# A change to a kernel

A Trainium2 kernel in raw Bass. Each change is traced through the code before it is run; then its result is given, and at the end why.

## The reference

~~~python
import numpy as np
import jax
import jax.numpy as jnp
def _softmax(x, axis=-1):
    return jax.nn.softmax(x, axis=axis)
def _gelu(x):
    return jax.nn.gelu(x, approximate=True)
def _silu(x):
    return jax.nn.silu(x)
def _sigmoid(x):
    return jax.nn.sigmoid(x)
def _layernorm(x, axis=-1, eps=1e-05):
    m = jnp.mean(x, axis=axis, keepdims=True)
    v = jnp.var(x, axis=axis, keepdims=True)
    return (x - m) / jnp.sqrt(v + eps)
def _scatter_add(tgt, idx, src, axis=0):
    return tgt.at[idx].add(src)
def _segment_sum(src, seg, n):
    return jax.ops.segment_sum(src, seg, n)
kernel_name = 'mk_adj_preln_d1_adj_r2_d2340b'
def setup_inputs(seed: int=0):
    np.random.seed(seed)
    _w = jnp.asarray
    def _rec_inputs():
        import jax
        import jax.numpy as jnp
        _gk = jax.random.key(seed)
        x = -0.0005207 + 1.001 * jax.random.normal(jax.random.fold_in(_gk, 1), (8192, 128), jnp.float32)
        _a = jax.random.bernoulli(jax.random.fold_in(_gk, 2), 0.000244141, (8192, 8192))
        _a = jnp.logical_or(_a, jnp.swapaxes(_a, -1, -2))
        _a = jnp.logical_or(_a, jnp.eye(8192, dtype=bool))
        _af = _a.astype(jnp.float32)
        _af = _af * jax.random.uniform(jax.random.fold_in(_gk, 3), (8192, 8192), jnp.float32, 0.05, 1)
        adj = _af
        return (x, adj)
    x, adj = _rec_inputs()
    def _L0_gnn_setup():
        import jax, jax.numpy as jnp
        import numpy as np
        N = 4096
        D_IN = 128
        D_OUT = 128
        key = jax.random.key(seed)
        k1, k2, k3 = jax.random.split(key, 3)
        x = jax.random.normal(k1, (N, D_IN), dtype=jnp.float32)
        adj = jax.random.uniform(k2, (N, N), dtype=jnp.float32)
        W = jax.random.normal(k3, (D_OUT, D_IN), dtype=jnp.float32) * (1.0 / np.sqrt(D_IN))
        return {'x': x, 'adj': adj, 'W': W}
    _L0_gnn_all = _L0_gnn_setup()
    _L0_gnn_in = {k: v for k, v in _L0_gnn_all.items() if k in ('W',)}
    del _L0_gnn_all
    return {'x': x, 'adj': adj, 'L0_gnn_W': _L0_gnn_in['W']}
def reference(x, adj, L0_gnn_W):
    import jax
    import jax.numpy as jnp
    def _L0_gnn_ref(x, adj, W):
        import jax, jax.numpy as jnp
        import numpy as np
        N = 4096
        D_IN = 128
        D_OUT = 128
        A_hat = adj + jnp.eye(adj.shape[0], dtype=adj.dtype)
        d_inv_sqrt = jnp.sum(A_hat, axis=1) ** (-0.5)
        A_norm = d_inv_sqrt[:, None] * A_hat * d_inv_sqrt[None, :]
        support = x @ W.T
        out = A_norm @ support
        return jax.nn.relu(out)
    h = jnp.maximum(_layernorm(x, axis=-1), 0.0)
    x = x + _L0_gnn_ref(h, adj, L0_gnn_W)
    return x
_drawn_inputs = setup_inputs
def setup_inputs(seed=0):
    import zlib
    import numpy as np
    out = dict(_drawn_inputs(seed))
    spreads = {}
    factors = {}
    for name, (base, spread) in spreads.items():
        noise = np.random.default_rng([zlib.crc32(name.encode()), seed]).standard_normal(out[name].shape)
        drawn = base * np.exp(spread * noise) if base else spread * noise
        out[name] = jnp.asarray(drawn.astype(out[name].dtype))
    for name, factor in factors.items():
        out[name] = (out[name] * factor).astype(out[name].dtype)
    return out
~~~

## The kernel

This version passes the check below. Lines that stand in the diff are not repeated here, as marked.

~~~python
import concourse.bass as bass
from concourse import mybir
from contextlib import ExitStack
F32 = mybir.dt.float32
F32R = mybir.dt.float32r
ALU = mybir.AluOpType
ACT = mybir.ActivationFunctionType
AX = mybir.AxisListType
def gnn_kernel(nc: bass.Bass, x: bass.AP, adj: bass.AP, w: bass.AP, out: bass.AP):
    P = 128
    N, D = x.shape
    G = 512
    NB = N // G
    R = G // P
# ... lines 15 to 20 stand in the diff
    CHAIN_X = TX + 5
    CHAIN_D = 1 + R
    adj_v = adj.rearrange("(i r p) j -> i p r j", r=R, p=P)
    x_v = x.rearrange("(t p) f -> p t f", p=P)
    out_v = out.rearrange("(t p) f -> p t f", p=P)
    ctx = ExitStack()
    with ctx:
        def sb(name, shape, dt=F32):
            return ctx.enter_context(nc.sbuf_tensor(name, shape, dt))
        def pb(name, shape):
            return ctx.enter_context(nc.psum_tensor(name, shape, F32))
        def sem(name):
            return ctx.enter_context(nc.semaphore(name))
        ident = sb("ident", [P, P])
        w_sb = sb("w_sb", [D, D])
        wT = sb("wT", [D, D])
        support = sb("support", [P, NT, D])
        acc = sb("acc", [D, N])
# ... lines 39 to 45 stand in the diff
        total = sb("total", [P, R])
        power = sb("power", [P, TX])
        root = sb("root", [P, R])
        dinv = sb("dinv", [P, NT])
        stats = sb("stats", [P, NT, 6])
        mean2 = sb("mean2", [P, NT])
        gap = sb("gap", [P, NT])
        var = sb("var", [P, NT])
        rstd = sb("rstd", [P, NT])
        shift = sb("shift", [P, NT])
# ... lines 56 to 71 stand in the diff
        h_ok, hT_ps, hT_ok, sup_ps, sup_ok = sem("h_ok"), sem("hT_ps"), sem("hT_ok"), sem("sup_ps"), sem("sup_ok")
        row_done = sem("row_done")
        tp_done, hi_done, lo_done = sem("tp_done"), sem("hi_done"), sem("lo_done")
        used = sem("used")
        bank_free = sem("bank_free")
        degree_chain, s_ready = sem("degree_chain"), sem("s_ready")
        fin_ok, back_done, t_ok, y_ok, o_ok = sem("fin_ok"), sem("back_done"), sem("t_ok"), sem("y_ok"), sem("o_ok")
        ld_xin = [sem(f"ld_xin{i}") for i in range(2)]
        st_out = [sem(f"st_out{i}") for i in range(2)]
        passed = {e: sem(f"passed_{e}") for e in ("sp", "act", "dve", "pool")}
# ... lines 82 to 96 stand in the diff
                if chosen is not None:
                    chosen()
                return
            with eng.If(condition):
                then()
            if otherwise is not None:
# ... lines 103 to 166 stand in the diff
            pool.wait_ge(ident_ok, 1)
            nc.gpsimd.affine_select(out=ident[:], in_=ident[:], compare_op=ALU.not_equal, fill=1.0, base=0,
                                    pattern=[[-1, P]], channel_multiplier=1).then_inc(ident_ok, 1)
            nc.gpsimd.memset(power[:], -0.5).then_inc(ident_ok, 1)
            pool.wait_ge(ident_ok, 3)
            for q in range(XC):
                pool.wait_ge(var_ok, q + 1)
                ts = slice(q * TX, (q + 1) * TX)
                nc.gpsimd.tensor_tensor(rstd[:, ts], var[:, ts], power[:], ALU.pow).then_inc(rstd_ok, 1)
            with pool.Fori(0, NB) as k:
                pool.wait_ge(total_ok, k + 1)
# ... lines 178 to 203 stand in the diff
                finish(m, c)
            for c in range(2):
                pool.wait_ge(st_out[c], 16 * NB // 2)
        @block.tensor
        def _(pe):
            pe.sem_inc(used, 4)
            pe.wait_ge(ident_ok, 2)
            pe.wait_ge(ld_w, 16)
            nc.tensor.transpose(prod[0][:, :D], w_sb[:], ident[:]).then_inc(wT_ps, 1)
            def h_transpose(b, c):
                pe.wait_ge(h_ok, R * (b + 1))
                for r in range(R):
                    ins = nc.tensor.transpose(pre[0][:, r * P:(r + 1) * P], h[c][:, r, :], ident[:])
                ins.then_inc(hT_ps, 1)
            def h_product(b, c):
                pe.wait_ge(hT_ok, b + 1)
                for r in range(R):
                    ins = nc.tensor.matmul(pre[1][:, r * D:(r + 1) * D], hT[c][:, r * P:(r + 1) * P], wT[:],
                                           start=True, stop=True)
                ins.then_inc(sup_ps, 1)
            pe.wait_ge(wT_ok, 1)
            h_transpose(0, 0)
            h_product(0, 0)
            h_transpose(1, 1)
            with pe.Fori(0, NB // 2 - 1) as m:
                for c in (1, 0):
                    b = 2 * m + 2 - c
                    pe.wait_ge(sup_ok, b)
                    h_product(b, c)
# ... lines 233 to 257 stand in the diff
                    v = k * NB + g * VU + c
# ... lines 259 to 265 stand in the diff
                            else:
# ... lines 267 to 278 stand in the diff
                            rows_back(g * VU + c - 1)
            groups(pe, body)
# ... lines 281 to 289 stand in the diff
            def layernorm(b, c):
                act.wait_ge(stats_ok, b // (TX // R) + 1)
                for r in range(R):
                    t = b * R + r
                    nc.scalar.activation(h[c][:, r, :], support[:, bass.ds(t, 1), :].rearrange("p a f -> p (a f)"),
# ... lines 295 to 302 stand in the diff
                layernorm(c, c % 2)
                first_sums(0, c)
            with act.Fori(1, GROUPS) as g:
                for c in range(VU):
# ... lines 307 to 327 stand in the diff
                end = is_last(k) and step_end
                for c in range(VU):
                    s = g * VU + c
                    v = k * NB + s
                    for half in range(2):
                        q = 2 * v + half
                        act.wait_ge(used, q + 1)
# ... lines 335 to 351 stand in the diff
                relu(i)
        @block.vector
        def _(dve):
            for n in range(2):
                nc.vector.memset(acc[:, n * (N // 2):(n + 1) * (N // 2)], 0.0).then_inc(bank_free, 1)
            dve.wait_ge(wT_ps, 1)
            nc.vector.tensor_copy(wT[:], prod[0][:, :D]).then_inc(wT_ok, 1)
            for q in range(XC):
                dve.wait_ge(ld_x[q], 16)
                done = q * CHAIN_X
                with dve.Fori(q * TX, (q + 1) * TX) as t:
                    nc.vector.bn_stats(stats[:, bass.ds(t, 1), :].rearrange("p a s -> p (a s)"),
                                       support[:, bass.ds(t, 1), :].rearrange("p a f -> p (a f)")).then_inc(stats_chain, 1)
                dve.wait_ge(stats_chain, done + TX)
                ts = slice(q * TX, (q + 1) * TX)
                even, odd = stats[:, ts, 0:3], stats[:, ts, 3:6]
                nc.vector.tensor_tensor(mean2[:, ts], even[:, :, 1], odd[:, :, 1], ALU.add).then_inc(stats_chain, 1)
                nc.vector.tensor_tensor(gap[:, ts], even[:, :, 1], odd[:, :, 1], ALU.subtract).then_inc(stats_chain, 1)
                nc.vector.tensor_tensor(var[:, ts], even[:, :, 2], odd[:, :, 2], ALU.add).then_inc(stats_chain, 1)
                dve.wait_ge(stats_chain, done + TX + 2)
                nc.vector.scalar_tensor_tensor(out=gap[:, ts], in0=gap[:, ts], scalar=D / 4, in1=gap[:, ts],
                                               op0=ALU.mult, op1=ALU.mult).then_inc(stats_chain, 1)
                dve.wait_ge(stats_chain, done + TX + 4)
                nc.vector.tensor_tensor(var[:, ts], var[:, ts], gap[:, ts], ALU.add).then_inc(stats_chain, 1)
                dve.wait_ge(stats_chain, done + CHAIN_X)
                nc.vector.tensor_scalar(var[:, ts], var[:, ts], 1 / D, EPS, ALU.mult, ALU.add).then_inc(var_ok, 1)
                dve.wait_ge(rstd_ok, q + 1)
                nc.vector.scalar_tensor_tensor(out=shift[:, ts], in0=mean2[:, ts], scalar=-0.5, in1=rstd[:, ts],
                                               op0=ALU.mult, op1=ALU.mult).then_inc(stats_ok, 1)
            def hT_out(b, c):
                dve.wait_ge(hT_ps, b + 1)
                nc.vector.tensor_copy(hT[c][:], pre[0][:]).then_inc(hT_ok, 1)
            def support_out(b):
                dve.wait_ge(sup_ps, b + 1)
                nc.vector.tensor_copy(support[:, bass.ds(b * R, R), :].rearrange("p a f -> p (a f)"),
                                      pre[1][:]).then_inc(sup_ok, 1)
            hT_out(0, 0)
            with dve.Fori(0, NB // 2 - 1) as m:
                for c in (1, 0):
                    b = 2 * m + 2 - c
                    hT_out(b, c)
                    support_out(b - 1)
            hT_out(NB - 1, 1)
            support_out(NB - 2)
            support_out(NB - 1)
            def add_totals(i):
                nc.vector.tensor_reduce(total[:], part[:, bass.ds(i * R, R), :], AX.X, ALU.add).then_inc(degree_chain, 1)
                dve.wait_ge(degree_chain, i * CHAIN_D + 1)
                nc.vector.tensor_scalar(total[:], total[:], 1.0, None, ALU.add).then_inc(total_ok, 1)
            def scale_support(i, par):
                dve.wait_ge(root_ok, i + 1)
                nc.vector.tensor_copy(dinv[:, bass.ds(i * R, R)], root[:])
                for r in range(R):
                    nc.vector.tensor_scalar(s_hi[par][:, r, :],
                                            support[:, bass.ds(i * R + r, 1), :].rearrange("p a f -> p (a f)"),
                                            root[:, r:r + 1], None, ALU.mult).then_inc(degree_chain, 1)
                for r in range(R):
                    dve.wait_ge(degree_chain, i * CHAIN_D + 2 + r)
                    ins = nc.vector.scalar_tensor_tensor(
                        out=s_lo[par][:, r, :],
                        in0=support[:, bass.ds(i * R + r, 1), :].rearrange("p a f -> p (a f)"),
# ... lines 413 to 436 stand in the diff
                ins.then_inc(t_ok, 1)
# ... lines 438 to 446 stand in the diff
                    v = k * NB + g * VU + c
                    step_ends = step_end and not end and c == VU - 1
                    if step_ends:
# ... lines 450 to 468 stand in the diff
            combine(NB - 1)
_INS = ['x', 'adj', 'L0_gnn_W']
_OUTS = [((8192, 128), 'float32')]
def kernel(**inputs):
    import numpy as _np
    import concourse.bacc as _bacc
    from concourse import mybir as _mybir
    from concourse.bass_utils import run_bass_kernel_spmd as _run
    nc = _bacc.Bacc("TRN2", target_bir_lowering=False, num_devices=1)
    arrays, args = {}, []
    for name in _INS:
        a = _np.ascontiguousarray(inputs[name])
        arrays[f"in_{name}_dram"] = a
        args.append(nc.dram_tensor(f"in_{name}_dram", a.shape, _mybir.dt.from_np(a.dtype), kind="ExternalInput").ap())
    for i, (shape, dtype) in enumerate(_OUTS):
        dt = _mybir.dt.from_np(_np.dtype(dtype))
        args.append(nc.dram_tensor(f"out_{i}_dram", shape, dt, kind="ExternalOutput").ap())
    gnn_kernel(nc, *args)
    r = _run(nc, [arrays], core_ids=[0])
    got = tuple(r.results[0][f"out_{i}_dram"] for i in range(len(_OUTS)))
    return got[0]
~~~

## The check

Each version is built for the chip and then run in the instruction-level simulator with its race detector on. The run must end, and the outputs must be finite and agree with the reference within bounds. A version can fail by a data race, a semaphore race, a deadlock, NaN or inf, wrong values, a read of memory that it has not written, or a refusal by the build. The simulator fills memory that was never written with NaN and refuses most reads of bytes that still belong to an earlier tile.

## Change 1, to the kernel above

~~~diff
--- before.py
+++ after.py
@@ -15,6 +15,7 @@
     NT = N // P
     VU = 4
     GROUPS = NB // VU
+    KEPT = 2
     XC = 4
     TX = NT // XC
     EPS = 1e-5
@@ -39,7 +40,9 @@
         col = [sb(f"col{i}", [P, R, G]) for i in range(VU)]
         row = [sb(f"row{i}", [P, R, G]) for i in range(VU)]
         hi = [sb(f"hi{i}", [P, 2 * G], F32R) for i in range(4)]
-        lo = [sb(f"lo{i}", [P, 2 * G], F32R) for i in range(4)]
+        lo = [sb(f"lo{i}", [P, 2 * G], F32R) for i in range(2)]
+        diag = sb("diag", [P, R, G])
+        above = [sb(f"above{i}", [P, R, G]) for i in range(2)]
         s_hi = [sb(f"s_hi{i}", [P, R, D], F32R) for i in range(2)]
         s_lo = [sb(f"s_lo{i}", [P, R, D], F32R) for i in range(2)]
         part = sb("part", [P, NT, NB])
@@ -56,16 +59,17 @@
         h = [sb(f"h{i}", [P, R, D]) for i in range(2)]
         hT = [sb(f"hT{i}", [D, R * P]) for i in range(2)]
         unread = [h[0].rearrange("p r d -> p (r d)"), h[1].rearrange("p r d -> p (r d)"), hT[0], hT[1]]
-        fin = [sb(f"fin{i}", [D, G]) for i in range(2)]
-        y = [sb(f"y{i}", [P, R, D]) for i in range(2)]
-        xin = [sb(f"xin{i}", [P, R, D]) for i in range(2)]
-        o = [sb(f"o{i}", [P, R, D]) for i in range(2)]
+        fin = [row[0][:, i, :] for i in range(2)]
+        y = [row[0][:, 2 + i, :].rearrange("p (r d) -> p r d", d=D) for i in range(2)]
+        xin = [row[3][:, i, :].rearrange("p (r d) -> p r d", d=D) for i in range(2)]
+        o = [row[3][:, 2 + i, :].rearrange("p (r d) -> p r d", d=D) for i in range(2)]
         tp = [pb(f"tp{i}", [P, 2 * G]) for i in range(2)]
         prod = [pb(f"prod{i}", [P, G]) for i in range(2)]
         pre = [pb(f"pre{i}", [P, G]) for i in range(2)]
         ld_w, ident_ok, wT_ps, wT_ok = sem("ld_w"), sem("ident_ok"), sem("wT_ps"), sem("wT_ok")
         ld_x = [sem(f"ld_x{i}") for i in range(XC)]
         ld_col = [sem(f"ld_col{i}") for i in range(VU)]
+        ld_diag, ld_above = sem("ld_diag"), [sem(f"ld_above{i}") for i in range(2)]
         ld_row = [sem(f"ld_row{i}") for i in range(VU)]
         stats_chain, stats_ok = sem("stats_chain"), sem("stats_ok")
         var_ok, rstd_ok, total_ok, root_ok = sem("var_ok"), sem("rstd_ok"), sem("total_ok"), sem("root_ok")
@@ -82,15 +86,20 @@
         block = ctx.enter_context(nc.Block())
         def stand(eng, name):
             eng.sem_inc(passed[name], 1)
-        def later(k, g, c, ahead):
-            g, c = g + (c + ahead) // VU, (c + ahead) % VU
-            return (k + 1, g - GROUPS, c) if isinstance(g, int) and g >= GROUPS else (k, g, c)
+        def later(k, par, g, c):
+            g, c = g + (c + 1) // VU, (c + 1) % VU
+            return (k + 1, 1 - par, 0, c) if isinstance(g, int) and g == GROUPS else (k, par, g, c)
         def is_last(k):
             return isinstance(k, int) and k == NB - 1
         def target(k, g, c):
-            return (k + 1 + g * VU + c) & (NB - 1)
+            s = g * VU + c
+            if isinstance(s, int) and s < KEPT:
+                return (k - s) & (NB - 1) if isinstance(k, int) else (k + NB - s) & (NB - 1)
+            return (k + 1 + s - KEPT) & (NB - 1)
         def within(value, least, most):
             return value if isinstance(value, int) else value.with_bounds(min_val=least, max_val=most)
+        def leaving(n):
+            return NB - 1 - n if isinstance(n, int) and n < KEPT else n - KEPT
         def either(eng, condition, then, otherwise):
             if isinstance(condition, bool):
                 chosen = then if condition else otherwise
@@ -103,64 +112,99 @@
                 with eng.Else():
                     otherwise()
         def summed(k, g, c):
-            return not is_last(k) and g * VU + c < NB - 1 - k
-        def in_row_stream(k, g, c):
-            if is_last(k) or (isinstance(g, int) and g * VU + c == NB - 1):
+            s = g * VU + c
+            if is_last(k) or (isinstance(s, int) and s < KEPT):
                 return False
-            return k < ((g * VU + c + 1) & (NB - 1))
+            return s < NB - 1 - k + KEPT
+        def in_row_stream(k, s):
+            if is_last(k) or (isinstance(s, int) and s >= NB - 1 - KEPT):
+                return False
+            return k < s + 1
         def groups(eng, body):
+            def step(k, par):
+                body(k, par, 0, False)
+                with eng.Fori(1, GROUPS - 1) as g:
+                    body(k, par, g, False)
+                body(k, par, GROUPS - 1, True)
             with eng.Fori(0, NB // 2 - 1) as k2:
                 for par in range(2):
-                    k = k2 * 2 + par
-                    with eng.Fori(0, GROUPS - 1) as g:
-                        body(k, par, g, False)
-                    body(k, par, GROUPS - 1, True)
-            with eng.Fori(0, GROUPS - 1) as g:
-                body(NB - 2, 0, g, False)
-            body(NB - 2, 0, GROUPS - 1, True)
+                    step(k2 * 2 + par, par)
+            step(NB - 2, 0)
             for g in range(GROUPS):
                 body(NB - 1, 1, g, g == GROUPS - 1)
+        def visited(par, g, c):
+            if isinstance(g, int) and g == 0 and c < KEPT:
+                return diag if c == 0 else above[1 - par]
+            return col[c]
+        def wait_visited(eng, k, par, g, c):
+            if isinstance(g, int) and g == 0 and c < KEPT:
+                if c == 0:
+                    eng.wait_ge(ld_diag, 16 * (k + 1))
+                else:
+                    eng.wait_ge(ld_above[1 - par], 8 * (k - par) + 16)
+            elif c < KEPT:
+                eng.wait_ge(ld_col[c], 16 * ((GROUPS - 1) * k + g))
+            else:
+                eng.wait_ge(ld_col[c], 16 * (GROUPS * k + g + 1))
+        SIDE = {NB - 3: 0, NB - 2: 1}
+        def side_block(k, par, s):
+            if not isinstance(s, int) or s not in SIDE or is_last(k) or (s == NB - 2 and isinstance(k, int) and k == NB - 2):
+                return None
+            if s == NB - 3:
+                return diag, k + 1, ld_diag, 16 * (k + 2)
+            return above[1 - par], within(k + 2, 2, NB - 1), ld_above[1 - par], 8 * (k - par) + 32
         @block.sync
         def _(sp):
-            def load_row(i, j, c):
-                sp.dma_start(row[c][:], adj_v[bass.ds(i, 1), :, :, bass.ds(j * G, G)]
-                             .rearrange("a p r c -> (a p) r c")).then_inc(ld_row[c], 16)
-            def load_col(k, g, c):
-                i = target(k, g, c)
-                sp.dma_start(col[c][:], adj_v[bass.ds(i, 1), :, :, bass.ds(k * G, G)]
-                             .rearrange("a p r c -> (a p) r c")).then_inc(ld_col[c], 16)
+            def load(buffer, i, j, ready):
+                sp.dma_start(buffer[:], adj_v[bass.ds(i, 1), :, :, bass.ds(j * G, G)]
+                             .rearrange("a p r c -> (a p) r c")).then_inc(ready, 16)
             sp.dma_start(w_sb[:], w).then_inc(ld_w, 16)
             assert XC == VU
             for q in range(XC):
                 sp.dma_start(support[:, q * TX:(q + 1) * TX, :], x_v[:, q * TX:(q + 1) * TX, :]).then_inc(ld_x[q], 16)
-                load_row(0, q, q)
-            with sp.Fori(1, GROUPS) as g:
+                if q == 0:
+                    load(diag, 0, 0, ld_diag)
+                elif q == 1:
+                    load(above[0], 0, 1, ld_above[0])
+                else:
+                    load(row[q], 0, q, ld_row[q])
+            for c in range(2):
+                load(row[c], 0, VU + c, ld_row[c])
+            for c in range(2, VU):
+                sp.wait_ge(row_done, c + 1)
+                load(row[c], 0, VU + c, ld_row[c])
+            with sp.Fori(2, GROUPS) as g:
                 for c in range(VU):
                     sp.wait_ge(row_done, (g - 1) * VU + c + 1)
                     stand(sp, "sp")
-                    load_row(0, g * VU + c, c)
-            for c in range(VU):
-                load_col(0, 0, c)
-                sp.wait_ge(row_done, NB - VU + c + 1)
-                load_row(1, 1 + c, c)
-            def body(k, par, g, step_end):
-                end = is_last(k) and step_end
-                for c in range(VU):
-                    v = k * NB + g * VU + c
-                    if not end:
-                        sp.wait_ge(lo_done, 2 * v + 2)
+                    load(row[c], 0, g * VU + c, ld_row[c])
+            load(above[1], NB - 1, 0, ld_above[1])
+            def step(k, par):
+                for s in range(NB):
+                    g, c = divmod(s, VU)
+                    v = k * NB + s
+                    first = isinstance(k, int) and k == 0 and g == 0
+                    if not first:
+                        sp.wait_ge(lo_done, 2 * v - 2 * VU + 2)
                         stand(sp, "sp")
-                        load_col(*later(k, g, c, VU))
-                        kr, gr, _ = later(k, g, c, VU)
-                        if is_last(kr):
-                            continue
-                        j = gr * VU + c + 1
-                        sp.wait_ge(row_done, v + NB + 1)
-                        stand(sp, "sp")
-                        either(sp, in_row_stream(kr, gr, c),
-                               lambda: load_row(within(kr + 1, 1, NB - 1), within(j, 1, NB - 1), c),
-                               lambda: sp.sem_inc(ld_row[c], 16))
-            groups(sp, body)
+                    if s >= KEPT:
+                        load(col[c], target(k, g, c), k, ld_col[c])
+                    if is_last(k):
+                        continue
+                    if s == VU:
+                        load(diag, k + 1, k + 1, ld_diag)
+                    if s == VU + 1 and not (isinstance(k, int) and k == NB - 2):
+                        load(above[1 - par], within(k + 1, 1, NB - 2), within(k + 2, 2, NB - 1), ld_above[1 - par])
+                    sp.wait_ge(row_done, v + NB - VU + 1)
+                    stand(sp, "sp")
+                    either(sp, in_row_stream(k, s),
+                           lambda: load(row[c], within(k + 1, 1, NB - 1), s + 1 + KEPT, ld_row[c]),
+                           lambda: sp.sem_inc(ld_row[c], 16))
+            step(0, 0)
+            with sp.Fori(0, NB // 2 - 1) as k2:
+                step(k2 * 2 + 1, 1)
+                step(k2 * 2 + 2, 0)
+            step(NB - 1, 1)
         @block.gpsimd
         def _(pool):
             nc.gpsimd.memset(ident[:], 0.0).then_inc(ident_ok, 1)
@@ -178,26 +222,28 @@
                 stand(pool, "pool")
                 nc.gpsimd.tensor_tensor(root[:], total[:], power[:, :R], ALU.pow).then_inc(root_ok, 1)
             def load_xin(i, c):
-                pool.dma_start(xin[c][:], x_v[:, bass.ds(i * R, R), :]).then_inc(ld_xin[c], 16)
+                pool.dma_start(xin[c], x_v[:, bass.ds(i * R, R), :]).then_inc(ld_xin[c], 16)
             def finish(m, c):
-                i = 2 * m + c
+                n = 2 * m + c
+                i = leaving(n)
                 pool.wait_ge(ld_xin[c], 16 * (m + 1))
                 if not isinstance(m, int):
                     pool.wait_ge(st_out[c], 16 * m)
-                pool.wait_ge(y_ok, i + 1)
-                nc.gpsimd.tensor_tensor(o[c][:], y[c][:], xin[c][:], ALU.add).then_inc(o_ok, 1)
-                pool.wait_ge(o_ok, i + 1)
+                pool.wait_ge(y_ok, n + 1)
+                nc.gpsimd.tensor_tensor(o[c], y[c], xin[c], ALU.add).then_inc(o_ok, 1)
+                pool.wait_ge(o_ok, n + 1)
                 stand(pool, "pool")
-                pool.dma_start(out_v[:, bass.ds(i * R, R), :], o[c][:]).then_inc(st_out[c], 16)
+                pool.dma_start(out_v[:, bass.ds(i * R, R), :], o[c]).then_inc(st_out[c], 16)
+            pool.wait_ge(row_done, NB * NB)
             for c in range(2):
-                load_xin(c, c)
+                load_xin(leaving(c), c)
             for c in range(2):
                 finish(0, c)
-                load_xin(2 + c, c)
+                load_xin(leaving(2 + c), c)
             with pool.Fori(1, NB // 2 - 1) as m:
                 for c in range(2):
                     finish(m, c)
-                    load_xin(2 * m + 2 + c, c)
+                    load_xin(leaving(2 * m + 2 + c), c)
             m = NB // 2 - 1
             for c in range(2):
                 pool.wait_ge(st_out[c], 16 * m)
@@ -233,25 +279,25 @@
                     h_transpose(b + 1, 1 - c)
             pe.wait_ge(sup_ok, NB - 1)
             h_product(NB - 1, 1)
-            def transposes(k, g, c, half):
+            def transposes(k, par, g, c, half):
                 if half == 0:
-                    pe.wait_ge(ld_col[c], 16 * (k * GROUPS + g + 1))
+                    wait_visited(pe, k, par, g, c)
                 for jj in range(2):
                     j = 2 * half + jj
                     for r in range(R):
                         ins = nc.tensor.transpose(tp[half][:, jj * G + r * P:jj * G + (r + 1) * P],
-                                                  col[c][:, r, j * P:(j + 1) * P], ident[:])
+                                                  visited(par, g, c)[:, r, j * P:(j + 1) * P], ident[:])
                 ins.then_inc(tp_done, 1)
-            def rows_back(i):
-                c = i % 2
-                pe.wait_ge(fin_ok, i + 1)
-                if i >= 2:
-                    pe.wait_ge(t_ok, i - 1)
+            def rows_back(n):
+                c = n % 2
+                pe.wait_ge(fin_ok, n + 1)
+                if n >= 2:
+                    pe.wait_ge(t_ok, n - 1)
                 for r in range(R):
                     ins = nc.tensor.transpose(pre[c][:, r * D:(r + 1) * D], fin[c][:, r * P:(r + 1) * P], ident[:])
                 ins.then_inc(back_done, 1)
-            transposes(0, 0, 0, 0)
-            transposes(0, 0, 0, 1)
+            transposes(0, 0, 0, 0, 0)
+            transposes(0, 0, 0, 0, 1)
             def body(k, par, g, step_end):
                 end = is_last(k) and step_end
                 for c in range(VU):
@@ -259,7 +305,7 @@
                     for half in range(2):
                         pe.wait_ge(lo_done, 2 * v + half + 1)
                         if not (end and c == VU - 1):
-                            transposes(*later(k, g, c, 1), half)
+                            transposes(*later(k, par, g, c), half)
                         if half == 0:
                             if is_last(k) and g * VU + c >= 2:
                                 pe.wait_ge(fin_ok, g * VU + c - 1)
@@ -267,12 +313,12 @@
                                 pe.wait_ge(bank_free, v + 1)
                             if c == 0:
                                 pe.wait_ge(s_ready, k + 1)
-                        a = (2 * c + half) % 4
+                        at_hi, at_lo = hi[(2 * c + half) % 4], lo[half]
                         for jj in range(2):
                             j = 2 * half + jj
                             at = slice(jj * G, (jj + 1) * G)
-                            for n, (s, m) in enumerate(((s_hi, hi), (s_lo, hi), (s_hi, lo))):
-                                ins = nc.tensor.matmul(prod[c % 2][:], s[par][:, j, :], m[a][:, at],
+                            for n, (s, m) in enumerate(((s_hi, at_hi), (s_lo, at_hi), (s_hi, at_lo))):
+                                ins = nc.tensor.matmul(prod[c % 2][:], s[par][:, j, :], m[:, at],
                                                        start=(j == 0 and n == 0), stop=(j == R - 1 and n == 2))
                         ins.then_inc(used, 1)
                         if is_last(k) and half == 0 and v > NB * (NB - 1):
@@ -281,9 +327,9 @@
             rows_back(NB - 1)
         @block.scalar
         def _(act):
-            def row_sums(i, j, c):
-                for r in range(R):
-                    ins = nc.scalar.activation(row[c][:, r, :], row[c][:, r, :], ACT.Copy,
+            def row_sums(i, j, block):
+                for r in range(R):
+                    ins = nc.scalar.activation(block[:, r, :], block[:, r, :], ACT.Copy,
                                                accum_out=part[:, bass.ds(i * R + r, 1), bass.ds(j, 1)]
                                                .rearrange("p a b -> p (a b)"))
                 return ins
@@ -295,8 +341,13 @@
                                          ACT.Relu, bias=shift[:, bass.ds(t, 1)],
                                          scale=rstd[:, bass.ds(t, 1)]).then_inc(h_ok, 1)
             def first_sums(g, c):
-                act.wait_ge(ld_row[c], 16 * (g + 1))
-                row_sums(0, g * VU + c, c).then_inc(row_done, 1)
+                block = row[c]
+                if isinstance(g, int) and g == 0 and c < KEPT:
+                    block = diag if c == 0 else above[0]
+                    act.wait_ge(ld_diag if c == 0 else ld_above[0], 16)
+                else:
+                    act.wait_ge(ld_row[c], 16 * (g if c < KEPT else g + 1))
+                row_sums(0, g * VU + c, block).then_inc(row_done, 1)
             for c in range(VU):
                 if c >= 2:
                     act.wait_ge(hT_ps, c - 1)
@@ -307,21 +358,23 @@
                     act.wait_ge(hT_ps, g * VU + c - 1)
                     layernorm(g * VU + c, c % 2)
                     first_sums(g, c)
-            def block_sums(k, g, c):
+            def late_half_sums(block, i, j, to):
+                for r in range(R // 2, R):
+                    nc.scalar.activation(to[r - R // 2], block[:, r, :], ACT.Copy,
+                                         accum_out=part[:, bass.ds(i * R + r, 1), bass.ds(j, 1)]
+                                         .rearrange("p a b -> p (a b)"))
+            def block_sums(k, par, g, c):
                 i = target(k, g, c)
-                act.wait_ge(ld_col[c], 16 * (k * GROUPS + g + 1))
+                wait_visited(act, k, par, g, c)
                 stand(act, "act")
-                def sums():
-                    for r in range(R // 2, R):
-                        nc.scalar.activation(unread[c % 2 * 2 + r - R // 2][:], col[c][:, r, :], ACT.Copy,
-                                             accum_out=part[:, bass.ds(i * R + r, 1), bass.ds(k, 1)]
-                                             .rearrange("p a b -> p (a b)"))
-                either(act, summed(k, g, c), sums, None)
-            def relu(i):
-                act.wait_ge(t_ok, i + 1)
-                for r in range(R):
-                    ins = nc.scalar.activation(y[i % 2][:, r, :], y[i % 2][:, r, :], ACT.Relu,
-                                               scale=dinv[:, i * R + r:i * R + r + 1])
+                either(act, summed(k, g, c), lambda: late_half_sums(
+                    col[c], i, k, [unread[c % 2 * 2][:], unread[c % 2 * 2 + 1][:]]), None)
+            def relu(n):
+                act.wait_ge(t_ok, n + 1)
+                for r in range(R):
+                    t = leaving(n) * R + r
+                    ins = nc.scalar.activation(y[n % 2][:, r, :], y[n % 2][:, r, :], ACT.Relu,
+                                               scale=dinv[:, t:t + 1])
                 ins.then_inc(y_ok, 1)
             act.wait_ge(sup_ps, NB)
             def body(k, par, g, step_end):
@@ -335,17 +388,24 @@
                         act.wait_ge(tp_done, q + 1)
                         nc.scalar.activation(hi[(2 * c + half) % 4][:], tp[half][:], ACT.Copy).then_inc(hi_done, 1)
                         if half == 0:
-                            block_sums(k, g, c)
+                            block_sums(k, par, g, c)
                     if is_last(k):
                         if s >= 3:
                             relu(s - 3)
                         continue
-                    act.wait_ge(ld_row[c], 16 * (GROUPS * (k + 1) + g + 1))
+                    side = side_block(k, par, s)
+                    if side is not None:
+                        block, j, ready, count = side
+                        act.wait_ge(ready, count)
+                        stand(act, "act")
+                    act.wait_ge(ld_row[c], 16 * (GROUPS * (k + 1) + g + 1 - (c < KEPT)))
                     stand(act, "act")
-                    either(act, in_row_stream(k, g, c),
-                           lambda: row_sums(within(k + 1, 1, NB - 1), within(s + 1, 1, NB - 1), c)
+                    if side is not None:
+                        late_half_sums(block, k + 1, j, [row[c][:, 0, :], row[c][:, 1, :]])
+                    either(act, in_row_stream(k, s),
+                           lambda: row_sums(within(k + 1, 1, NB - 1), within(s + 1 + KEPT, 1, NB - 1), row[c])
                            .then_inc(row_done, 1),
-                           lambda: nc.scalar.activation(row[c][:, 0, 0:1], row[c][:, 0, 0:1], ACT.Copy)
+                           lambda: nc.scalar.activation(row[c][:, 3, 0:1], row[c][:, 3, 0:1], ACT.Copy)
                            .then_inc(row_done, 1))
             groups(act, body)
             for i in range(NB - 3, NB):
@@ -413,24 +473,27 @@
                         scalar=root[:, r:r + 1], in1=s_hi[par][:, r, :].bitcast(F32),
                         op0=ALU.mult, op1=ALU.subtract)
                 ins.then_inc(s_ready, 1)
-            def block_sums(k, g, c):
+            def early_half_sums(block, i, j):
+                nc.vector.tensor_reduce(part[:, bass.ds(i * R, R // 2), bass.ds(j, 1)].rearrange("p r a -> p (r a)"),
+                                        block[:, 0:R // 2, :], AX.X, ALU.add)
+            def block_sums(k, par, g, c):
                 i = target(k, g, c)
-                dve.wait_ge(ld_col[c], 16 * (k * GROUPS + g + 1))
+                wait_visited(dve, k, par, g, c)
                 stand(dve, "dve")
-                either(dve, summed(k, g, c), lambda: nc.vector.tensor_reduce(
-                    part[:, bass.ds(i * R, R // 2), bass.ds(k, 1)].rearrange("p r a -> p (r a)"),
-                    col[c][:, 0:R // 2, :], AX.X, ALU.add), None)
-            def remainder(k, g, c, half):
-                dve.wait_ge(hi_done, 2 * (k * NB + g * VU + c) + half + 1)
-                a = (2 * c + half) % 4
-                nc.vector.tensor_tensor(lo[a][:], tp[half][:], hi[a][:].bitcast(F32), ALU.subtract).then_inc(lo_done, 1)
-            def combine(i):
-                c = i % 2
-                dve.wait_ge(back_done, i + 1)
-                if i >= 2:
-                    dve.wait_ge(o_ok, i - 1)
-                for r in range(R):
-                    t = i * R + r
+                either(dve, summed(k, g, c), lambda: early_half_sums(col[c], i, k), None)
+            def remainder(k, par, g, c, half):
+                q = 2 * (k * NB + g * VU + c) + half
+                dve.wait_ge(used, q + 3)
+                dve.wait_ge(hi_done, q + 1)
+                nc.vector.tensor_tensor(lo[half][:], tp[half][:], hi[(2 * c + half) % 4][:].bitcast(F32),
+                                        ALU.subtract).then_inc(lo_done, 1)
+            def combine(n):
+                c = n % 2
+                dve.wait_ge(back_done, n + 1)
+                if n >= 2:
+                    dve.wait_ge(o_ok, n - 1)
+                for r in range(R):
+                    t = leaving(n) * R + r
                     ins = nc.vector.scalar_tensor_tensor(
                         out=y[c][:, r, :], in0=support[:, t, :], scalar=dinv[:, t:t + 1],
                         in1=pre[c][:, r * D:(r + 1) * D], op0=ALU.mult, op1=ALU.add)
@@ -438,9 +501,10 @@
             dve.wait_ge(row_done, NB)
             add_totals(0)
             scale_support(0, 0)
-            remainder(0, 0, 0, 0)
-            block_sums(0, 0, 0)
-            remainder(0, 0, 0, 1)
+            remainder(0, 0, 0, 0, 0)
+            remainder(0, 0, 0, 0, 1)
+            dve.wait_ge(ld_above[1], 16)
+            nc.vector.tensor_reduce(part[:, (NB - 1) * R:NB * R, 0], above[1][:], AX.X, ALU.add)
             def body(k, par, g, step_end):
                 end = is_last(k) and step_end
                 for c in range(VU):
@@ -450,19 +514,26 @@
                         dve.wait_ge(row_done, NB * k + 2 * NB - 1)
                         add_totals(k + 1)
                     if not (end and c == VU - 1):
-                        following = later(k, g, c, 1)
+                        following = later(k, par, g, c)
                         remainder(*following, 0)
                         if step_ends:
                             scale_support(k + 1, 1 - par)
                         block_sums(*following)
+                        side = side_block(k, par, g * VU + c)
+                        if side is not None:
+                            block, j, ready, count = side
+                            dve.wait_ge(ready, count)
+                            early_half_sums(block, k + 1, j)
                         remainder(*following, 1)
                     i = target(k, g, c)
                     dve.wait_ge(used, 4 + 2 * v + 2)
                     rows = acc[:, bass.ds(i * G, G)]
                     if is_last(k):
-                        nc.vector.tensor_tensor(fin[c % 2][:], prod[c % 2][:], rows, ALU.add).then_inc(fin_ok, 1)
-                        if i >= 1:
-                            combine(i - 1)
+                        if g == 0 and c == 0:
+                            dve.wait_ge(row_done, NB * NB)
+                        nc.vector.tensor_tensor(fin[c % 2], prod[c % 2][:], rows, ALU.add).then_inc(fin_ok, 1)
+                        if g * VU + c >= 1:
+                            combine(g * VU + c - 1)
                     else:
                         nc.vector.tensor_tensor(rows, prod[c % 2][:], rows, ALU.add).then_inc(bank_free, 1)
             groups(dve, body)
~~~

### Trace

1. The diff, hunk by hunk:
- KEPT = 2.
- `lo` goes from 4 to 2 buffers. `diag` and `above[2]` are new.
- `fin`/`y` become views of `row[0]`, and `xin`/`o` views of `row[3]`. `ld_diag` and `ld_above` are new.
- `later`, `target`, `leaving`, `summed`, `in_row_stream`, `groups`, `visited`, `wait_visited` and `side_block` are rewritten or added.
- The SP block is rewritten with its own step loop.
- Pool stores blocks in `leaving` order after a `row_done` wait.
- PE reads `visited(...)` and `lo[half]`.
- ACT and DVE gain side-block sums.
- DVE `remainder` waits on `used`, and the last step waits on `row_done`.

2. Constants and space. N=8192, G=512, NB=16, R=4, GROUPS=4. Removed: two `lo` (8192 B) and eight 2048 B buffers (16384 B), together 24576 B. Added: three 8192 B buffers, 24576 B. Growth is zero.

3. Coverage of columns. Step k has targets k, k-1, then k+s-1 for s=2..15, which is k+1..k+14 mod 16. All 16 appear once. In the last step s=0→15, s=1→14 and s≥2→s-2, which `leaving` repeats.

4. Does row k+1 get every sum?
- Blocks j≤k come from column visits. `s < NB - 1 - k + KEPT` gives s≤16-k, hence i≤15. At k=0, s stops at 15 (i=14), and block (15,0) is summed by the added reduce on `above[1]`.
- j=k+1 is the side block at s=13, and j=k+2 the one at s=14.
- j=s+3≥k+3 is the row stream, with `k < s + 1` and s≤12.
- `add_totals(k+1)` waits for row_done 16k+31, which includes ACT's s=14 side sums.
The sums are complete.

5. Start-up row counts. Row 0 uses `diag`, `above[0]`, row[2], row[3], then row[0..1] for j=4,5. `first_sums` at g=1, c=0 waits 16*1, and row[0] has had one load. row[2] is reloaded after row_done 3, when j=2 has been summed. Before step 0 row[0] has three loads and row[2] four. SP step 0, s=0 waits row_done 13, so j=12 is consumed, and ACT then waits 16*(4+0+1-1)=64 for c=0: four. These agree.

6. Counts of the kept blocks. `ld_diag`: one load at start, one per step. The visit waits 16(k+1) and the side waits 16(k+2). `ld_above[1]`: block (15,0) gives 16 for visit k=0. The step 0 load gives 32, matching `8*(k-par)+32`; visit k=2 waits 16+16=32. `ld_above[0]`: step 15 waits 8*14+16=128, from one initial load plus steps 1,3,...,13, eight in all.

7. Is a kept buffer overwritten while still read? At step k, s=5, SP waits lo_done 2(v-4)+2, both halves of visit s=1, the last reader of `above[1-par]`. The step 0 reduce on `above[1]` is issued on DVE before visit 1's remainders; the Trainium skill calls the VectorE queue strict FIFO. `diag` is overwritten at s=4 after visit s=0 of the same step. ACT's side sums from the previous step precede the hi copies of that visit, and lo_done depends on those copies. No conflict found.

8. Two `lo` buffers. PE starts `used` at 4. `remainder` q waits q+3, which needs product q-2 (4+(q-2)+1), the previous reader of `lo[half]`. For v+1, half 0, q=2v+2 waits 2v+5, reached by product 2v. PE needs lo_done 2v+1 for that, already produced. At a step boundary the half 0 remainder comes before `scale_support`, and half 1 waits on products of the old step. No cycle.

9. Row aliases. row_done totals 16+15*16=256=`NB * NB`. Pool waits for it before loading `xin`, and DVE waits before the first `fin`. ACT's scratch writes to row[1] and row[2] at s=13 and 14 precede the row_done of those entries. `y` and `o` are written only after these waits in their chains.

10. Columns. For c<2, loads occur at s=4,8,12 (c=0) and s=5,9,13 (c=1), and the wait 16(3k+g) at k=0, g=1 is 16. For c≥2 there are four loads per step. Both agree.

11. SP's loops. The sequence is `step(0, 0)`, then `with sp.Fori(0, NB // 2 - 1) as k2:` with `step(k2 * 2 + 1, 1)` and `step(k2 * 2 + 2, 0)`, then `step(NB - 1, 1)`. The end is exclusive: `groups` uses the same range and adds NB-2 itself. So k2 runs 0..6. First trip: steps 1 and 2. Middle, k2=3: steps 7 and 8. Last, k2=6: steps 13 and 14. Step 14 therefore runs inside the loop with k symbolic, unlike in `groups`, where 14 is a Python integer.

12. Does the guard for step 14 act? The line is `if s == VU + 1 and not (isinstance(k, int) and k == NB - 2):`. SP's only integer k values are 0 and 15. For the symbolic k, `isinstance(k, int)` is false, so the load is emitted for every trip, 14 included. At k=12 it reads (13,14), valid. At k=14, par=0, it is `load(above[1], within(k + 1, 1, NB - 2), within(k + 2, 2, NB - 1), ld_above[1])`, with block row 15 and block column 16. Both exceed their declared maxima, 14 and 15.

13. What does that address? Column offset 16*512=8192 is the full row length. For rows 7680..8190 of `adj` the flat address falls in the next row. For row 8191 it starts at 8192*8192, exactly past the tensor, and reads 512 floats there. `with_bounds` as called states a range to the builder; no printed line clamps the value, and the expression stays k+2.

14. Does SP reach it? It needs lo_done 2(229-4)+2=452 at v=14*16+5=229, ordinary progress of the last-but-one step. Nobody reads the loaded data: `side_block` returns None for integer k=14 at s=14, and step 15 uses `above[0]`. The output would not be spoiled; the fault is the access itself.

15. Weighing. The sums, counts, aliasing and the shorter `lo` ring all close. One fault remains, certain on every schedule: at step 14 the SP queue loads block (15,16) of a 16 by 16 block matrix, because its guard tests for a Python integer that this loop never supplies. The declared bounds should let the build pass, so an out-of-bounds access (or a violated register bound) late in the run is the expected failure.

Verdict before the run: it reads memory that it has not written, or goes out of bounds (chance of passing: 7 in 100).

### Result

The version failed with a data race.

~~~text
RaceCondition: Single-core race (core 0)
READ(part) without proper synchronization with prior op WRITE(part) which is DVE instruction #200, but this READ is only synchronized with DVE instructions through #196.
Prior Instruction I-7740 : DVE TensorReduce out=[dt.float32@part_set:R[DVE_tmp_7745][[1024, 128], [16, 2]]] in=[dt.float32@above1_set:[[2048, 128], [512, 2], [1, 512]]] op=AluOpType.add axis=AxisListType.X 
Current Instruction I-7771 : DVE TensorReduce out=[dt.float32@total_set:[[4, 128], [1, 4]]] in=[dt.float32@part_set:R[DVE_tmp_7774][[1024, 128], [16, 4], [1, 16]]] op=AluOpType.add axis=AxisListType.X  update:S[degree_chain]++1
~~~

## Trying a fix

Instruction #200 is the s=14 side reduce of step 0: it reads above1 and writes rows 0 to 1 of `part` for block row k+1. `add_totals(k + 1)` reads them at s=15. DVE's order is s=13 side sum #195, remainder #196, `bank_free` add #197, remainder #198, column sum #199, side sum #200, remainder #201. The wait on `used` for s=14 reaches back through PE's `lo_done` wait to #196; the `row_done` wait covers ACT. `early_half_sums(block, k + 1, j)`, added by the change, is thus unordered. A repair needs a DVE completion at or after #200: #201 already increments `lo_done` to 2v+2, so no new count is needed. Separately, steps 12 to 14 of the trace hold: symbolic step 14 escapes the load guard.

~~~diff
--- before.py
+++ after.py
@@ -202,7 +202,9 @@
                            lambda: sp.sem_inc(ld_row[c], 16))
             step(0, 0)
-            with sp.Fori(0, NB // 2 - 1) as k2:
+            with sp.Fori(0, NB // 2 - 2) as k2:
                 step(k2 * 2 + 1, 1)
                 step(k2 * 2 + 2, 0)
+            step(NB - 3, 1)
+            step(NB - 2, 0)
             step(NB - 1, 1)
         @block.gpsimd
@@ -513,4 +515,5 @@
                     if step_ends:
                         dve.wait_ge(row_done, NB * k + 2 * NB - 1)
+                        dve.wait_ge(lo_done, 2 * v + 2)
                         add_totals(k + 1)
                     if not (end and c == VU - 1):
~~~

At s=15 DVE has already issued both remainders of visit v, so `lo_done` reaches 2v+2 without help from the totals: no deadlock, and #200 is covered. SP now runs steps 1 to 12 in the loop and 13 to 15 as integers, so the guard drops block (15,16) and every needed load count stays. No space is added. The main risk is another unsignalled access among the new buffers, hidden behind this early stop. Chance of passing: 77 in 100.

The patched version passed the check.

The pass confirms that the wait on `lo_done` orders the s=14 side sum before `add_totals`, and that nothing hidden behind it fails; no chip ran it. It cures the fault for the check. The change is kept whole; DVE gives up only some freedom, since it must see its last remainder complete before the totals. The SP hunk removes the bad load by the printed code, but no run tested it alone.

## Why change 1 failed

The rule comes from the checker's message, and the Trainium skill's VectorE page agrees that a same-engine read after write needs a wait. Before the change DVE's last sum into row block k+1 came at `s` = 0, with many waited-on increments before the totals.

The second fault has its own rule: a guard that tests `isinstance(k, int)` and then the value acts only where `k` is a Python integer. Inside `Fori` it lets the load through, and no printed line shows `within` clamping the address; it only states a range.

The skill's page also measured that one intervening DVE operation removes the stale read. Here the `lo` subtraction and the `acc` addition intervene, so a chip is likely unharmed by the missing wait (not run), and that wait mainly supplies the ordering the checker demands.

On a chip. Only the checker objects to this; by the code and the pages no harm to the result on a chip follows (not run).

The trace in hindsight. Step 4 went wrong. It closed with "`add_totals(k+1)` waits for row_done 16k+31, which includes ACT's s=14 side sums" and "The sums are complete". That counts only ACT's half; rows `0:R // 2` come from DVE, whose `tensor_reduce` carries no `then_inc`. Completeness of coverage was taken for ordering. The printed body shows the sum at `c` = 2 and the read at `c` = 3, with no wait on a later DVE increment between.

Step 15 repeated the error with "The sums, counts, aliasing and the shorter `lo` ring all close" and "One fault remains": the missing wait was another fault, and it came first. Step 7 holds for the reload of `above`, because that load waits on the `lo_done` of a DVE instruction issued after the reduce, which is the kind of wait that `add_totals` lacked.

The load of block (15,16) in steps 11 to 14 is a real second fault by the printed code. No run reached it, since it comes in step 14 and the race stopped the run in step 0. The patched version lacks it: its SP loop ends at step 12, and step 14 has an integer `k`.

To carry over. When a change adds a partial sum or moves it, split it by writing engine and find, for each half, a waited increment on a compute instruction or a drain of that engine issued at or after that write and before the read, or, where the reader is on that engine too, an explicit drain of that engine, even when writer and reader are both on VectorE.
